# A change to a kernel

A Trainium2 kernel in Tile. Each change is traced through the code before it is run; then its result is given, and at the end why.

## The inputs

The reference program's inputs, by name, type and shape:

~~~text
x: float32 [16, 128, 256]
ctx_1024: float32 [16, 128, 128]
fside_BxSx2_0: float32 [16, 128, 2]
mask_BxS2_bf1: bool [16, 128]
L0_xattn_Wq: float32 [256, 256]
L0_xattn_Wkv: float32 [128, 512]
L0_xattn_Wout: float32 [256, 256]
L0_xattn_bout: float32 [256]
L0_ffn_Wq: float32 [256, 512]
L0_ffn_keys: float32 [4, 128, 2, 64]
L0_ffn_e_down: float32 [2048, 256]
L0_ffn_e_up: float32 [2048, 256]
L1_xattn_Wq: float32 [256, 2048]
L1_xattn_Wk: float32 [128, 1024]
L1_xattn_Wv: float32 [128, 1024]
L1_xattn_Wo: float32 [2048, 256]
L1_ffn_Wr: float32 [256, 7]
L1_ffn_br: float32 [7]
L1_ffn_gate_bias: float32 [7]
L1_ffn_Wup: float32 [7, 256, 256]
L1_ffn_bup: float32 [7, 256]
L1_ffn_Wgate: float32 [7, 256, 256]
L1_ffn_bgate: float32 [7, 256]
L1_ffn_Wdown: float32 [7, 256, 256]
L1_ffn_bdown: float32 [7, 256]
L1_ffn_Wsu: float32 [256, 256]
L1_ffn_bsu: float32 [256]
L1_ffn_Wsg: float32 [256, 256]
L1_ffn_bsg: float32 [256]
L1_ffn_Wsd: float32 [256, 256]
L1_ffn_bsd: float32 [256]
L2_xattn_Wq: float32 [256, 256]
L2_xattn_bq: float32 [256]
L2_xattn_Wk: float32 [128, 256]
L2_xattn_bk: float32 [256]
L2_xattn_Wv: float32 [128, 256]
L2_xattn_bv: float32 [256]
L2_xattn_Wkv_dca: float32 [128, 512]
L2_xattn_bkv_dca: float32 [512]
L2_xattn_qn_w: float32 [16]
L2_xattn_qn_b: float32 [16]
L2_xattn_kn_w: float32 [16]
L2_xattn_kn_b: float32 [16]
L2_xattn_kn_dca_w: float32 [16]
L2_xattn_kn_dca_b: float32 [16]
L2_xattn_Wo: float32 [256, 256]
L2_xattn_bo: float32 [256]
L2_ffn_w1: float32 [682, 256]
L2_ffn_w3: float32 [682, 256]
L2_ffn_w2: float32 [256, 682]
L3_xattn_Wq: float32 [256, 2048]
L3_xattn_Wk: float32 [128, 2048]
L3_xattn_Wv: float32 [128, 2048]
L3_xattn_Wo: float32 [2048, 256]
L3_xattn_gq: float32 [128]
L3_xattn_gk: float32 [128]
L3_ffn_gate_w: float32 [1024, 256]
L3_ffn_up_w: float32 [1024, 256]
L3_ffn_down_w: float32 [256, 1024]
~~~

## The kernel

This version passes the check below. Parts that the changes do not touch are left out, as marked.

~~~python
from contextlib import ExitStack
import concourse.bass as bass
import concourse.tile as tile
from concourse import mybir
from concourse._compat import with_exitstack
from concourse.masks import make_identity
F32 = mybir.dt.float32
U32 = mybir.dt.uint32
U8 = mybir.dt.uint8
AF = mybir.ActivationFunctionType
ALU = mybir.AluOpType
AX = mybir.AxisListType
PSUM = bass.MemoryType.PSUM
P = 128
D = 256
B = 16
# ... lines 17 to 21 left out
ROWS = {}
# ... lines 23 to 30 left out
NALL = ROWS["bkv_main"][0]
def bc(ap, axis, n):
    u = ap.unsqueeze(axis)
    shape = list(u.shape)
    shape[axis] = n
    return u.to_broadcast(shape)
class Net:
    def __init__(self, ctx, tc, a, out, nb):
        self.ctx, self.tc, self.nc, self.a, self.out, self.nb = ctx, tc, tc.nc, a, out, nb
        self.turn = 0
    def evac(self, out, in_, eng=None):
        if eng is None:
            eng = "v" if self.turn % 2 else "s"
            self.turn += 1
        if eng == "v":
            self.nc.vector.tensor_copy(out, in_)
        else:
            self.nc.scalar.copy(out, in_)
    def setup(self):
        nc, tc, ctx, a = self.nc, self.tc, self.ctx, self.a
        self.cpool = cp = ctx.enter_context(tc.tile_pool(name="const", bufs=1))
        self.wpool = ctx.enter_context(tc.tile_pool(name="weights", bufs=1))
        self.x = [cp.tile([P, D], F32, tag=f"x{b}", name=f"x{b}") for b in range(self.nb)]
        nc.sync.dma_start(out=self.x[0], in_=a["x"][0])
        self.rows = cp.tile([P, NALL], F32, tag="rows", name="rows")
        nc.scalar.dma_start(out=self.rows, in_=a["rows"][0:NALL].partition_broadcast(P))
        for b in range(1, self.nb):
# ... lines 58 to 65 stand in the diff
        self.mask16 = self.consts[:, 4:8]
        self.iota8 = self.consts[:, 8:16]
        self.ident = cp.tile([P, P], F32, tag="ident", name="ident")
        make_identity(nc, self.ident)
        self.eps5 = cp.tile([P, 1], F32, tag="eps5", name="eps5")
        nc.gpsimd.memset(self.eps5, 1e-5)
        self.mhalf = cp.tile([P, 1], F32, tag="mhalf", name="mhalf")
        nc.gpsimd.memset(self.mhalf, -0.5)
        self.eps6 = cp.tile([P, 1], F32, tag="eps6", name="eps6")
        nc.gpsimd.memset(self.eps6, 1e-6)
        self.ones = cp.tile([P, P], F32, tag="ones", name="ones")
        nc.gpsimd.memset(self.ones, 1.0)
    def row(self, name):
        at, w = ROWS[name]
        return self.rows[:, at : at + w]
    def load(self, pool, name, tag):
        src = self.a[name]
        n = src.shape[1]
        t = pool.tile([P, n], F32, tag=tag, name=f"w_{name}")
        step = 2048
        for i, at in enumerate(range(0, n, step)):
            end = min(n, at + step)
            self.nc.sync.dma_start(out=t[:, at:end], in_=src[:, at:end])
        return t
    def rsqrt_pool(self, out, var, n):
        self.nc.gpsimd.tensor_tensor(out, var, self.eps5.to_broadcast([P, n]), ALU.add)
        self.nc.gpsimd.tensor_tensor(out, out, self.mhalf.to_broadcast([P, n]), ALU.pow)
    def ln(self, pool, bs, tag="xn", rsqrt=None):
# ... lines 94 to 96 left out
        mv = pool.tile([P, n, 2], F32, tag="ln_mv", name=f"mv{bs[0]}")
        for i, b in enumerate(bs):
            nc.vector.bn_stats(out=st[:, i, :], in_=self.x[b])
            nc.vector.bn_aggr(out=mv[:, i, :], in_=st[:, i, :])
        rs = pool.tile([P, n], F32, tag="ln_rs", name=f"rs{bs[0]}")
        if rsqrt:
            rsqrt(rs, mv[:, :, 1], n)
        else:
            sd = pool.tile([P, n], F32, tag="ln_sd", name=f"sd{bs[0]}")
            nc.scalar.activation(sd, mv[:, :, 1], AF.Sqrt, bias=self.eps5)
            nc.vector.reciprocal(rs, sd)
        xn = pool.tile([P, n, D], F32, tag=tag, name=f"xn{bs[0]}")
        for i, b in enumerate(bs):
            nc.vector.tensor_scalar(
                xn[:, i, :], self.x[b], mv[:, i, 0:1], rs[:, i : i + 1], ALU.subtract, ALU.mult
            )
        return xn
    def lnT(self, pool, psum, bs, ptag="tr", rsqrt=None):
        nc = self.nc
        xn = self.ln(pool, bs, rsqrt=rsqrt)
        n = len(bs)
        xT = pool.tile([P, 2, n * P], F32, tag="xnT", name=f"xnT{bs[0]}")
        for c in range(2):
            ps = psum.tile([P, 512], F32, tag=ptag, name=f"pxT{bs[0]}_{c}")
            for i in range(n):
                nc.tensor.transpose(
                    ps[:, i * P : (i + 1) * P], xn[:, i, c * P : (c + 1) * P], self.ident
                )
            self.evac(xT[:, c, :], ps[:, : n * P])
        return xn, xT
    def groups(self, n):
        return [list(range(at, min(at + n, self.nb))) for at in range(0, self.nb, n)]
    def transposes(self, psum, src, n, name, tag="tr"):
        ps = psum.tile([P, n, P], F32, tag=tag, name=name)
        for i in range(n):
            self.nc.tensor.transpose(ps[:, i, :], src(i), self.ident)
        return ps
    def rope_tables(self):
        nc = self.nc
        n = B * 4
        with self.tc.tile_pool(name="rope", bufs=1) as pool:
            self.cosT = self.cpool.tile([P, B, 4, 2], F32, tag="cosT", name="cosT")
            self.sinT = self.cpool.tile([P, B, 4, 2], F32, tag="sinT", name="sinT")
            pos = pool.tile([P, B, 2], F32, tag="pos", name="pos")
            nc.sync.dma_start(out=pos, in_=self.a["pos"])
            ang = pool.tile([P, B, 2, 2], F32, tag="ang", name="ang")
# ... lines 143 to 145 left out
            for shift, is_cos in ((TWO_PI / 4, True), (0.0, False)):
# ... lines 147 to 149 left out
                nc.vector.tensor_scalar(k, t, 1.0 / TWO_PI, MAGIC, ALU.mult, ALU.add)
                nc.vector.tensor_scalar(k, k, MAGIC, None, ALU.subtract)
                nc.vector.scalar_tensor_tensor(t, k, -TWO_PI_HI, t, ALU.mult, ALU.add)
                nc.vector.scalar_tensor_tensor(t, k, -TWO_PI_LO, t, ALU.mult, ALU.add)
# ... lines 154 to 156 left out
                s3 = s.rearrange("p (b q) -> p b q", b=B)
# ... lines 158 to 163 left out
    def l0_attn(self, w):
        nc, tc = self.nc, self.tc
        Wq = [w[:, s * 512 : (s + 1) * 512].rearrange("p (k n) -> p k n", k=2) for s in range(2)]
        Wk = [w[:, 1024 + s * D : 1024 + (s + 1) * D] for s in range(2)]
        Wv = w[:, 1536:1792]
        Wo = w[:, 1792:2304].rearrange("p (c n) -> p c n", c=2)
        with ExitStack() as es:
            op = es.enter_context(tc.tile_pool(name="l0o", bufs=1))
            xp = es.enter_context(tc.tile_pool(name="l0x", bufs=2))
            sp = es.enter_context(tc.tile_pool(name="l0s", bufs=2))
            ep = es.enter_context(tc.tile_pool(name="l0e", bufs=3))
            mm = es.enter_context(tc.tile_pool(name="l0mm", bufs=2, space=PSUM))
            sc = es.enter_context(tc.tile_pool(name="l0sc", bufs=1, space=PSUM))
            od = es.enter_context(tc.tile_pool(name="l0od", bufs=2, space=PSUM))
# ... lines 178 to 180 left out
            self.ones_of = c0[:, 6:262].rearrange("p (g r) -> p g r", g=8)
            self.spread = c0[:, 262:518].rearrange("p (c n) -> p c n", c=2)
            self.less = op.tile([P, 2, P], F32, tag="less", name="less")
            nc.gpsimd.tensor_tensor(self.less, bc(c0[:, 0:2], 2, P), bc(self.ones, 1, 2), ALU.mult)
# ... lines 185 to 187 left out
            groups = self.groups(4)
            parts = {}
            def rotate(gi, xT):
                qT, kT = self.l0_rotate(xp, sp, mm, groups[gi], xT, Wq, Wk)
                for i, b in enumerate(groups[gi]):
                    tok = slice(i * P, (i + 1) * P)
# ... lines 194 to 199 left out
            for b in range(self.nb):
                nxt = None
                if b + 1 < self.nb:
                    if b % 4 == 1 and b // 4 + 1 < len(groups):
                        ahead = self.lnT(xp, mm, groups[b // 4 + 1], ptag="mm")[1]
# ... lines 205 to 217 left out
    def l0_rotate(self, xp, sp, mm, bs, xT, Wq, Wk):
# ... lines 219 to 223 left out
            ps = mm.tile([P, 512], F32, tag="mm", name=f"pt{g}_{k}")
# ... lines 225 to 231 left out
        cT = self.ctxT[:, g : g + len(bs), :].rearrange("p b t -> p (b t)")
        qT = xp.tile([P, 2, n], F32, tag="qT", name=f"qT{g}")
        kT = xp.tile([P, 2, n], F32, tag="kT", name=f"kT{g}")
        for c in range(2):
            cols = slice(c * P, (c + 1) * P)
# ... lines 237 to 239 left out
                    ps = mm.tile([P, 512], F32, tag="mm", name=f"p{name}{g}_{c}_{s}")
# ... lines 241 to 250 left out
    def l0_blocks(self, sp, b, qT, kT):
# ... lines 252 to 258 left out
        now["mx"] = sp.tile([P, 32], F32, tag="mx", name=f"mx{b}")
        return now
    def l0_maxima(self, sp, sc, b, c, now):
        nc = self.nc
        S = sc.tile([P, 4, 4, P], F32, tag="s", name=f"S{b}_{c}")
        for j in range(4):
            rows = slice(32 * j, 32 * j + 32)
            nc.tensor.matmul(S[:, j], now["qT"][rows, c, :], now["kbd"][rows, c], start=True, stop=True)
        mx = now["mx"].rearrange("p (g i) -> p g i", i=4)
# ... lines 268 to 274 left out
        nc.gpsimd.tensor_copy(wide, bc(now["mx"], 1, 4))
        ps = mm.tile([P, P], F32, tag="mm", name=f"pmx{b}")
# ... lines 277 to 280 left out
    def l0_values(self, mm, b, now, vpad, Wv):
        nc = self.nc
        pv = mm.tile([P, 8, 4, 8], F32, tag="mm", name=f"pv{b}")
# ... lines 284 to 287 left out
    def l0_terms(self, ep, sc, b, c, now):
# ... lines 289 to 291 left out
        for j in range(4):
            rows = slice(32 * j, 32 * j + 32)
# ... lines 294 to 296 left out
        for j in range(4):
            rows = slice(32 * j, 32 * j + 32)
            nc.tensor.matmul(flat(T[:, j]), self.less[rows, c, :], flat(now["mxbd"][rows]), start=False, stop=True)
        E = ep.tile([P, 4, 4, P], F32, tag="E", name=f"E{b}_{c}")
# ... lines 301 to 303 left out
    def l0_heads(self, od, b, c, now, vpad):
# ... lines 305 to 307 left out
        o, E = now["o"], now["E"]
# ... lines 309 to 321 left out
    def l0_out(self, sp, mm, b, now, Wo):
        nc = self.nc
        o = now["o"]
        rs = sp.tile([P, P], F32, tag="rs", name=f"rs{b}")
        nc.vector.reciprocal(rs, o[:, 2, :])
        pr = mm.tile([P, 2, P], F32, tag="mm", name=f"pr{b}")
# ... lines 328 to 331 left out
        oT = sp.tile([P, 2, P], F32, tag="oT", name=f"oT{b}")
        nc.vector.tensor_tensor(oT, o[:, 0:2, :], rw, ALU.mult)
        nc.gpsimd.tensor_tensor(self.x[b], self.x[b], self.row("bout0"), ALU.add)
        py = mm.tile([P, D], F32, tag="mm", name=f"py{b}")
# ... lines 336 to 338 left out
    def project(self, sp, tr, mm, b, o, Wo, bias):
        nc = self.nc
        pT = self.transposes(tr, lambda i: o[:, i * P : (i + 1) * P], 2, f"poT{b}")
        oT = sp.tile([P, 2, P], F32, tag="oT", name=f"oT{b}")
        nc.scalar.copy(oT, pT)
        nc.gpsimd.tensor_tensor(self.x[b], self.x[b], self.row(bias), ALU.add)
        py = mm.tile([P, D], F32, tag="mm", name=f"py{b}")
        for c in range(2):
            nc.tensor.matmul(py, oT[:, c, :], Wo[:, c, :], start=c == 0, stop=c == 1)
        nc.vector.tensor_tensor(self.x[b], py, self.x[b], ALU.add)
    def l0_ffn(self, w):
        nc, tc = self.nc, self.tc
        Wq = w[:, 0:1024].rearrange("p (c n) -> p c n", c=2)
# ... lines 352 to 354 left out
        with ExitStack() as es:
            xp = es.enter_context(tc.tile_pool(name="f0x", bufs=2))
            sp = es.enter_context(tc.tile_pool(name="f0s", bufs=2))
            gp = es.enter_context(tc.tile_pool(name="f0g", bufs=8))
            hp = es.enter_context(tc.tile_pool(name="f0h", bufs=8))
            mm = es.enter_context(tc.tile_pool(name="f0mm", bufs=4, space=PSUM))
            rp = es.enter_context(tc.tile_pool(name="f0rp", bufs=3, space=PSUM))
            yp = es.enter_context(tc.tile_pool(name="f0yp", bufs=1, space=PSUM))
# ... lines 363 to 371 left out
                ps = mm.tile([P, 4, P], F32, tag="mm", name=f"fq{b}")
# ... lines 373 to 377 left out
                qT = sp.tile([P, 4, P], F32, tag="qT", name=f"fqT{b}")
# ... lines 379 to 382 left out
                ps = mm.tile([P, 4, P], F32, tag="mm", name=f"fh{b}_{q}")
# ... lines 384 to 407 left out
                        py = yp.tile([P, D], F32, tag="py", name=f"fy{b}")
# ... lines 409 to 414 left out
        for hp in range(2):
            ps = mm.tile([P, 512], F32, tag="mm", name=f"fs{b}_{hp}")
# ... lines 417 to 480 left out
        Wq = w[:, 0:4096].rearrange("p (c n) -> p c n", c=2)
        Wk = w[:, 4096:5120]
        Wv = w[:, 5120:6144]
        Wo = w[:, 6144:10240].rearrange("p (h n) -> p h n", h=16)
        scale = 1.0 / 128.0**0.5
# ... lines 486 to 507 left out
                kT = xp.tile([P, 8, n], F32, tag="kT", name=f"kT{bs[0]}")
                for h in range(8):
                    ps = mm.tile([P, 512], F32, tag="mm", name=f"pk{bs[0]}_{h}")
                    nc.tensor.matmul(ps[:, :n], Wk[:, h * P : (h + 1) * P], cT, start=True, stop=True)
                    self.evac(kT[:, h, :], ps[:, :n])
                qT = xp.tile([P, 16, n], F32, tag="qT", name=f"qT{bs[0]}", bufs=1)
                for h in range(16):
                    ps = mm.tile([P, 512], F32, tag="mm", name=f"pq{bs[0]}_{h}")
# ... lines 516 to 524 left out
                        ps = mm.tile([P, 512], F32, tag="mm", name=f"pv{b}_{s}")
# ... lines 526 to 529 left out
                    py = pop.tile([P, D], F32, tag="py", name=f"py{b}")
                    for grp in range(4):
                        S = mm.tile([P, 4, P], F32, tag="mm", name=f"S{b}_{grp}")
# ... lines 533 to 535 left out
                        E = sp.tile([P, 4, P], F32, tag="E", name=f"E{b}_{grp}")
                        nc.vector.tensor_tensor(E, S, bc(mb[:, b, :], 1, 4), ALU.add)
                        mx = sp.tile([P, 4], F32, tag="mx", name=f"mx{b}_{grp}")
                        nc.vector.tensor_reduce(mx, E, AX.X, ALU.max)
                        nc.vector.tensor_scalar(mx, mx, -BIG / 10, -scale, ALU.max, ALU.mult)
                        rs = sp.tile([P, 4], F32, tag="rs", name=f"rs{b}_{grp}")
# ... lines 542 to 551 left out
    def attend(self, sp, tr, pvp, py, b, grp, E, v, share, Wo):
        nc = self.nc
        pT = self.transposes(tr, lambda i: E[:, i, :], 4, f"pT{b}_{grp}")
        eT = sp.tile([P, 4, P], F32, tag="eT", name=f"eT{b}_{grp}")
        nc.vector.tensor_copy(eT, pT)
        po = pvp.tile([P, 4, P], F32, tag="po", name=f"po{b}_{grp}")
        for j in range(0, 4, share):
            nc.tensor.matmul(
                po[:, j : j + share, :].rearrange("p h q -> p (h q)"),
                v(4 * grp + j),
                eT[:, j : j + share, :].rearrange("p h q -> p (h q)"),
                start=True,
                stop=True,
            )
        oT = sp.tile([P, 4, P], F32, tag="oT", name=f"oT{b}_{grp}")
        self.evac(oT, po)
        for j in range(4):
            h = 4 * grp + j
            nc.tensor.matmul(py, oT[:, j, :], Wo[:, h, :], start=h == 0, stop=h == 15)
    def l1_ffn(self, w):
        nc, tc = self.nc, self.tc
        W = w[:, 0:12288].rearrange("p (e m c n) -> p e m c n", e=8, m=3, c=2)
# ... lines 574 to 576 left out
        with ExitStack() as es:
            op = es.enter_context(tc.tile_pool(name="f1o", bufs=1))
            xp = es.enter_context(tc.tile_pool(name="f1x", bufs=2))
            sp = es.enter_context(tc.tile_pool(name="f1s", bufs=2))
            tr = es.enter_context(tc.tile_pool(name="f1tr", bufs=2, space=PSUM))
# ... lines 582 to 584 left out
            groups = self.groups(4)
            ahead = self.lnT(xp, tr, groups[0])
            for gi, bs in enumerate(groups):
                _, xT = ahead
                if gi + 1 < len(groups):
                    ahead = self.lnT(xp, tr, groups[gi + 1])
                nb, n = len(bs), len(bs) * P
                probs = self.route(sp, mm, bs, xT, Wr)
                pT = tr.tile([8, 4, P], F32, tag="tr", name=f"prT{bs[0]}")
# ... lines 594 to 598 left out
                    ps = mm.tile([P, 512], F32, tag="mm", name=f"pbd{b}")
# ... lines 600 to 604 left out
                        ps = mm.tile([P, 512], F32, tag="mm", name=f"pu{bs[0]}_{e}_{m}")
# ... lines 606 to 612 left out
                        ps = mm.tile([P, 512], F32, tag="mm", name=f"pg{bs[0]}_{e}_{m}")
# ... lines 614 to 621 left out
                            ps = mm.tile([P, 2, D], F32, tag="mm", name=f"pd{b}_{e}")
# ... lines 623 to 630 left out
    def route(self, sp, mm, bs, xT, Wr):
        nc = self.nc
        g0, nb = bs[0], len(bs)
        small = lambda tag, dt=F32: sp.tile([P, nb, 8], dt, tag=tag, name=f"{tag}{g0}")
        ps = mm.tile([P, 4, 8], F32, tag="mm", name=f"pr{g0}")
# ... lines 636 to 669 left out
    def l2_attn(self, w):
        nc, tc = self.nc, self.tc
        Wq = w[:, 0:512].rearrange("p (c n) -> p c n", c=2)
        Wm = w[:, 512:1024]
        Wd = w[:, 1024:1536]
        Wo = w[:, 1536:2048].rearrange("p (c n) -> p c n", c=2)
        with ExitStack() as es:
            op = es.enter_context(tc.tile_pool(name="l2o", bufs=1))
            xp = es.enter_context(tc.tile_pool(name="l2x", bufs=2))
            sp = es.enter_context(tc.tile_pool(name="l2s", bufs=3))
            mm = es.enter_context(tc.tile_pool(name="l2mm", bufs=3, space=PSUM))
            tr = es.enter_context(tc.tile_pool(name="l2tr", bufs=3, space=PSUM))
            pvp = es.enter_context(tc.tile_pool(name="l2pv", bufs=2, space=PSUM))
# ... lines 683 to 690 left out
            ):
                for name, part in ((main, slice(0, 112)), (dca, slice(112, P))):
                    at, width = ROWS[name]
# ... lines 694 to 698 left out
            groups = self.groups(2)
            ahead = self.lnT(xp, tr, groups[0])
            for gi, bs in enumerate(groups):
                _, xT = ahead
                if gi + 1 < len(groups):
                    ahead = self.lnT(xp, tr, groups[gi + 1])
                nb = len(bs)
                qk = xp.tile([P, nb, 2, 16, 16], F32, tag="qk", name=f"qk{bs[0]}")
                v = xp.tile([P, nb, D], F32, tag="v", name=f"v{bs[0]}")
                for i, b in enumerate(bs):
                    pq = mm.tile([P, 512], F32, tag="mm", name=f"pq{b}")
# ... lines 710 to 716 left out
                    pk = mm.tile([P, 512], F32, tag="mm", name=f"pk{b}")
# ... lines 718 to 726 left out
    def norm_heads(self, sp, bs, qk, nw, nbi):
        nc = self.nc
        nb = len(bs)
# ... lines 730 to 735 left out
        sq = sp.tile([P, n, 16], F32, tag="nsq", name=f"nsq{bs[0]}", bufs=1)
# ... lines 737 to 739 left out
        nc.scalar.activation(r, r, AF.Sqrt, bias=self.eps6, scale=1.0 / 16)
# ... lines 741 to 745 left out
    def l2_batch(self, sp, mm, tr, pvp, b, qk, v, Wo):
        nc = self.nc
        qkf = qk.rearrange("p t h d -> p (t h d)")
        ps = self.transposes(tr, lambda i: qkf[:, i * P : (i + 1) * P], 4, f"pqkT{b}")
        qT = sp.tile([P, 2, P], F32, tag="qT", name=f"qT{b}", bufs=2)
        nc.scalar.copy(qT, ps[:, 0:2, :])
        kbd = sp.tile([P, 2, 4, P], F32, tag="kbd", name=f"kbd{b}", bufs=2)
        for c in range(2):
            nc.vector.tensor_tensor(kbd[:, c], bc(ps[:, 2 + c, :], 1, 4), bc(self.mask16, 2, P), ALU.mult)
        po = pvp.tile([P, 16, 16], F32, tag="po", name=f"po{b}")
        sets = (slice(0, 112), slice(112, P))
        for grp in range(4):
            c, j = grp // 2, grp % 2
            rows = slice(64 * j, 64 * j + 64)
            S = mm.tile([P, 4, P], F32, tag="mm", name=f"S{b}_{grp}")
            nc.tensor.matmul(
                S.rearrange("p h k -> p (h k)"),
                qT[rows, c, :],
                kbd[rows, c].rearrange("p h k -> p (h k)"),
# ... lines 765 to 767 left out
            mx = sp.tile([P, 2, 4], F32, tag="mx", name=f"mx{b}_{grp}")
            E = sp.tile([P, 4, P], F32, tag="E", name=f"E{b}_{grp}")
            for s, keys in enumerate(sets):
                nc.vector.tensor_reduce(mx[:, s, :], S[:, :, keys], AX.X, ALU.max)
            for s, keys in enumerate(sets):
                nc.vector.tensor_tensor(
                    E[:, :, keys], S[:, :, keys], bc(mx[:, s, :], 2, keys.stop - keys.start), ALU.subtract
                )
            nc.scalar.activation(E, E, AF.Exp, scale=0.25)
            rs = sp.tile([P, 2, 4], F32, tag="rs", name=f"rs{b}_{grp}")
            for s, keys in enumerate(sets):
                nc.vector.tensor_reduce(rs[:, s, :], E[:, :, keys], AX.X, ALU.add)
            nc.vector.reciprocal(rs, rs)
            for s, keys in enumerate(sets):
                nc.gpsimd.tensor_tensor(
                    E[:, :, keys], E[:, :, keys], bc(rs[:, s, :], 2, keys.stop - keys.start), ALU.mult
                )
            pT = self.transposes(tr, lambda i: E[:, i, :], 4, f"pT{b}_{grp}")
            eT = sp.tile([P, 4, P], F32, tag="eT", name=f"eT{b}_{grp}")
            nc.scalar.copy(eT, pT)
            for i in range(4):
                h = 4 * grp + i
                nc.tensor.matmul(po[:, h, :], eT[:, i, :], v[:, h * 16 : (h + 1) * 16], start=True, stop=True)
        o = sp.tile([P, D], F32, tag="o", name=f"o{b}")
        nc.scalar.copy(o, po.rearrange("p h d -> p (h d)"))
        self.project(sp, tr, mm, b, o, Wo, "bo2")
    def ternary(self, pool, psum, w, cols, parts, count):
        nc = self.nc
        n = len(cols)
        ab = pool.tile([P, n], F32, tag="ab", name=f"ab{cols[0][0]}")
        nc.gpsimd.memset(ab, 0.0)
        for i, ((at, end), p) in enumerate(zip(cols, parts)):
            nc.vector.tensor_reduce(ab[:p, i : i + 1], w[:p, at:end], AX.X, ALU.add, apply_absolute_value=True)
        tot = pool.tile([P, 1], F32, tag="tot", name=f"tot{cols[0][0]}")
        nc.vector.tensor_reduce(tot, ab, AX.X, ALU.add)
        ps = psum.tile([P, 512], F32, tag="mm", name=f"ptot{cols[0][0]}")
        nc.tensor.matmul(ps[:, 0:1], self.ones, tot, start=True, stop=True)
        s = pool.tile([P, 3], F32, tag="s", name=f"s{cols[0][0]}")
# ... lines 806 to 808 left out
        for i, ((at, end), p) in enumerate(zip(cols, parts)):
            W = w[:p, at:end]
            hi = pool.tile([P, end - at], F32, tag="hi", name=f"hi{at}")[:p]
            lo = pool.tile([P, end - at], F32, tag="lo", name=f"lo{at}")[:p]
            nc.vector.tensor_scalar(hi, W, s[:p, 1:2], s[:p, 0:1], ALU.is_gt, ALU.mult)
            nc.vector.tensor_scalar(lo, W, s[:p, 2:3], s[:p, 0:1], ALU.is_lt, ALU.mult)
            nc.vector.tensor_tensor(hi, hi, lo, ALU.subtract)
            nc.vector.tensor_tensor(hi, hi, W, ALU.subtract)
            nc.vector.tensor_tensor(W, W, hi, ALU.add)
    def l2_ffn(self, w):
# ... lines 819 to 821 left out
        chunks = [(at, min(P, H - at)) for at in range(0, H, P)]
        NC = len(chunks)
        with ExitStack() as es:
            xp = es.enter_context(tc.tile_pool(name="f2x", bufs=2))
            sp = es.enter_context(tc.tile_pool(name="f2s", bufs=2))
            tr = es.enter_context(tc.tile_pool(name="f2tr", bufs=2, space=PSUM))
            mm = es.enter_context(tc.tile_pool(name="f2mm", bufs=6, space=PSUM))
            groups = self.groups(4)
            ahead = self.lnT(xp, tr, groups[0])
            self.ternary(sp, mm, w, [(0, 2 * H)], [P], H * D)
            self.ternary(sp, mm, w, [(2 * H, 4 * H)], [P], H * D)
            o2 = 4 * H
            self.ternary(
                sp, mm, w, [(o2, o2 + 5 * D), (o2 + 5 * D, o2 + 6 * D)], [P, chunks[-1][1]], H * D
# ... lines 836 to 838 left out
            W2 = w[:, o2 : o2 + 6 * D].rearrange("p (k n) -> p k n", k=6)
            for gi, bs in enumerate(groups):
                _, xT = ahead
                if gi + 1 < len(groups):
                    ahead = self.lnT(xp, tr, groups[gi + 1])
                n = len(bs) * P
                gT = xp.tile([P, NC, n], F32, tag="gT", name=f"gT{bs[0]}")
                for k, (at, m) in enumerate(chunks):
                    p1 = mm.tile([P, 512], F32, tag="mm", name=f"p1_{bs[0]}_{k}")
                    p3 = mm.tile([P, 512], F32, tag="mm", name=f"p3_{bs[0]}_{k}")
                    for ps, Wx in ((p1, W1), (p3, W3)):
                        for c in range(2):
                            nc.tensor.matmul(
                                ps[:m, :n], Wx[:, c, at : at + m], xT[:, c, :], start=c == 0, stop=c == 1
                            )
                    nc.scalar.activation(gT[:m, k, :], p1[:m, :n], AF.Silu)
                    nc.vector.tensor_tensor(gT[:m, k, :], p3[:m, :n], gT[:m, k, :], ALU.mult)
                for i, b in enumerate(bs):
                    py = mm.tile([P, 512], F32, tag="mm", name=f"py{b}")
                    for k, (at, m) in enumerate(chunks):
                        nc.tensor.matmul(
                            py[:, :D], gT[:m, k, i * P : (i + 1) * P], W2[:m, k, :], start=k == 0, stop=k == NC - 1
                        )
                    nc.vector.tensor_tensor(self.x[b], py[:, :D], self.x[b], ALU.add)
    def l3_attn(self, w):
# ... lines 864 to 961 stand in the diff
        t3 = t.rearrange("p (k j) -> p k j", j=32)
        sc = pool.tile([P, nblk], F32, tag=f"{tag}sc", name=f"{tag}sc")
        nc.vector.tensor_reduce(sc, t3, AX.X, ALU.max, apply_absolute_value=True)
        nc.vector.tensor_scalar(sc, sc, 1.0 / 448.0, 1e-30, ALU.mult, ALU.max)
        rc = pool.tile([P, nblk], F32, tag=f"{tag}rc", name=f"{tag}rc")
        nc.vector.reciprocal(rc, sc)
        nc.vector.tensor_tensor(t3, t3, bc(rc, 2, 32), ALU.mult)
        m = pool.tile([P, n], F32, tag=f"{tag}m", name=f"{tag}m")
        nc.vector.tensor_scalar(m.bitcast(U32), t.bitcast(U32), 0x7F800000, None, ALU.bitwise_and)
        nc.vector.tensor_scalar(m, m, 2.0**-6, 1.5 * 2.0**20, ALU.max, ALU.mult)
        nc.vector.tensor_tensor(t, t, m, ALU.add)
        nc.vector.tensor_tensor(t, t, m, ALU.subtract)
        nc.gpsimd.tensor_tensor(t3, t3, bc(sc, 2, 32), ALU.mult)
    def l3_ffn(self, w):
        nc, tc = self.nc, self.tc
        with ExitStack() as es:
            op = es.enter_context(tc.tile_pool(name="f3o", bufs=1))
            xp = es.enter_context(tc.tile_pool(name="f3x", bufs=2))
            sp = es.enter_context(tc.tile_pool(name="f3s", bufs=2))
            tr = es.enter_context(tc.tile_pool(name="f3tr", bufs=3, space=PSUM))
            mm = es.enter_context(tc.tile_pool(name="f3mm", bufs=4, space=PSUM))
            W = [op.tile([P, 2, 1024], F32, tag=f"W{m}", name=f"W{m}") for m in range(2)]
            W.append(op.tile([P, 8, D], F32, tag="W2", name="W2"))
            for m in range(3):
                for q in range(2):
                    cols = w[:, m * 2048 + q * 1024 : m * 2048 + (q + 1) * 1024]
                    self.quantize(sp, cols, 32, "h")
                for r in range(0, 16, 4):
                    ps = self.transposes(
                        tr, lambda j: w[:, m * 2048 + (r + j) * P : m * 2048 + (r + j + 1) * P], 4, f"pW{m}_{r}"
                    )
                    if m < 2:
                        out = W[m][:, :, (r // 2) * P : (r // 2 + 2) * P].rearrange("p c (o k) -> p o c k", o=2)
                        self.evac(out, ps.rearrange("p (o c) k -> p o c k", o=2))
                    else:
                        o, k = r // 8, r % 8
                        self.evac(W[2][:, k : k + 4, o * P : (o + 1) * P], ps)
            for bs in self.groups(4):
                xn = self.ln(xp, bs)
                for i, b in enumerate(bs):
                    xq = xn[:, i, :]
                    self.quantize(sp, xq, 8, "x")
                    ps = self.transposes(tr, lambda j: xq[:, j * P : (j + 1) * P], 2, f"pxq{b}")
                    xT = sp.tile([P, 2, P], F32, tag="xT", name=f"xqT{b}")
                    nc.scalar.copy(xT, ps)
                    h = sp.tile([P, 1024], F32, tag="h", name=f"h{b}")
                    for s in range(2):
                        cols = slice(s * 512, (s + 1) * 512)
                        pg = mm.tile([P, 512], F32, tag="mm", name=f"pg{b}_{s}")
                        pu = mm.tile([P, 512], F32, tag="mm", name=f"pu{b}_{s}")
                        for ps, m in ((pg, 0), (pu, 1)):
                            for c in range(2):
                                nc.tensor.matmul(ps, xT[:, c, :], W[m][:, c, cols], start=c == 0, stop=c == 1)
                        nc.scalar.activation(h[:, cols], pg, AF.Silu)
                        nc.vector.tensor_tensor(h[:, cols], pu, h[:, cols], ALU.mult)
                    self.quantize(sp, h, 32, "h")
                    hT = sp.tile([P, 8, P], F32, tag="hT", name=f"hT{b}")
                    for s in range(2):
                        ps = self.transposes(tr, lambda j: h[:, (4 * s + j) * P : (4 * s + j + 1) * P], 4, f"phT{b}_{s}")
                        nc.scalar.copy(hT[:, 4 * s : 4 * s + 4, :], ps)
                    py = mm.tile([P, 512], F32, tag="mm", name=f"py{b}")
                    for k in range(8):
                        nc.tensor.matmul(py[:, :D], hT[:, k, :], W[2][:, k, :], start=k == 0, stop=k == 7)
                    nc.vector.tensor_tensor(self.x[b], py[:, :D], self.x[b], ALU.add)
                    nc.sync.dma_start(out=self.out[b], in_=self.x[b])
    def run(self):
        tc = self.tc
        self.setup()
        plan = [
            ("w_l0", "even", [self.l0_attn]), ("w_f0", "odd", [self.l0_ffn]),
            ("w_l1", "even", [self.l1_attn]), ("w_f1", "odd", [self.l1_ffn]),
            ("w_l2", "even", [self.l2_attn, self.l2_ffn]),
            ("w_l3", "odd", [self.l3_attn]), ("w_f3", "even", [self.l3_ffn]),
        ]
        loaded = []
        pools = [None, self.wpool]
        for i, (_, _, stages) in enumerate(plan):
            if i == 0:
                with tc.tile_pool(name="w0", bufs=1) as pool:
                    loaded = [self.load(pool, *plan[0][:2]), self.load(self.wpool, *plan[1][:2])]
                    self.rope_tables()
                    self.l0_attn(loaded[0])
                pools[0] = self.ctx.enter_context(tc.tile_pool(name="weights0", bufs=1))
            else:
                for stage in stages:
                    stage(loaded[i])
            if i + 2 < len(plan):
                loaded.append(self.load(pools[i % 2], *plan[i + 2][:2]))
@with_exitstack
def tile_net(ctx: ExitStack, tc: tile.TileContext, a, out, nb=B):
    Net(ctx, tc, a, out, nb).run()
def pack(np, i):
    def rows(w):
        k = w.shape[0] // P
        return w.reshape(k, P, w.shape[1]).transpose(1, 0, 2).reshape(P, -1)
    cat = lambda *x: np.ascontiguousarray(np.concatenate(x, axis=1))
    o = {}
    o["x"] = np.ascontiguousarray(i["x"])
    o["ctxT"] = np.ascontiguousarray(i["ctx_1024"].transpose(2, 0, 1).reshape(P, B * P))
    o["pos"] = np.ascontiguousarray(i["fside_BxSx2_0"].transpose(1, 0, 2))
    o["mask"] = np.ascontiguousarray(i["mask_BxS2_bf1"]).view(np.uint8).reshape(B * P)
    swap = np.arange(D) ^ 1
    wk0 = i["L0_xattn_Wkv"][:, :D]
    o["w_l0"] = cat(
        rows(i["L0_xattn_Wq"]), rows(i["L0_xattn_Wq"][:, swap]), wk0, wk0[:, swap],
        i["L0_xattn_Wkv"][:, D:], rows(i["L0_xattn_Wout"]),
    )
    r = np.arange(P) % 32
    j = np.arange(P) // 32
    c0 = np.zeros((P, 518), np.float32)
    for c in range(2):
# ... lines 1073 to 1075 left out
    for k in range(8):
        c, q = k // 4, k % 4
        c0[:, 6 + 32 * k + k : 6 + 32 * k + 32 : 8] = 1.0
        for g in range(4):
            at = 262 + c * P + 32 * g + 8 * q
            c0[32 * g + k, at : at + 8] = 1.0
    o["c0"] = c0
    kb = np.zeros((2, 64, 4, 2, P), np.float32)
    for s in range(2):
        kb[s, :, :, s, :] = i["L0_ffn_keys"][:, :, s, :].transpose(2, 0, 1)
    o["w_f0"] = cat(
        rows(i["L0_ffn_Wq"]), kb.reshape(P, 4 * 2 * P), rows(i["L0_ffn_e_down"].T), rows(i["L0_ffn_e_up"])
    )
    o["w_l1"] = cat(rows(i["L1_xattn_Wq"]), i["L1_xattn_Wk"], i["L1_xattn_Wv"], rows(i["L1_xattn_Wo"]))
    w1 = []
    for e in range(7):
        w1 += [rows(i["L1_ffn_Wup"][e]), rows(i["L1_ffn_Wgate"][e]), rows(i["L1_ffn_Wdown"][e])]
    w1 += [rows(i["L1_ffn_Wsu"]), rows(i["L1_ffn_Wsg"]), rows(i["L1_ffn_Wsd"]), rows(i["L1_ffn_Wr"])]
    for e, s in (("L1_ffn_bup", "L1_ffn_bsu"), ("L1_ffn_bgate", "L1_ffn_bsg")):
        both = np.concatenate([i[e], i[s][None]], axis=0)
        w1.append(both.reshape(8, 2, P).transpose(2, 0, 1).reshape(P, 16))
    o["w_f1"] = cat(*w1)
    o["bdown"] = np.ascontiguousarray(np.concatenate([i["L1_ffn_bdown"], i["L1_ffn_bsd"][None]], axis=0))
    def by_kind(kv):
        s = kv.shape[:-1]
        return kv.reshape(*s, 16, 2, 16).swapaxes(-3, -2).reshape(*s, 512)
    Wm = by_kind(np.concatenate([i["L2_xattn_Wk"], i["L2_xattn_Wv"]], axis=1))
    bm = by_kind(np.concatenate([i["L2_xattn_bk"], i["L2_xattn_bv"]]))
    w2t = np.zeros((6 * P, D), np.float32)
    w2t[:682] = i["L2_ffn_w2"].T
    o["w_l2"] = cat(
# ... lines 1107 to 1113 stand in the diff
        ("bout0", i["L0_xattn_bout"]), ("br", i["L1_ffn_br"]), ("gbias", i["L1_ffn_gate_bias"]),
        ("bq2", i["L2_xattn_bq"]), ("qn_w", i["L2_xattn_qn_w"]), ("kn_w", i["L2_xattn_kn_w"]),
        ("qn_b", i["L2_xattn_qn_b"]), ("kn_b", i["L2_xattn_kn_b"]), ("bo2", i["L2_xattn_bo"]),
        ("bkv_main", bm), ("bkv_dca", i["L2_xattn_bkv_dca"]),
        ("knd_w", i["L2_xattn_kn_dca_w"]), ("knd_b", i["L2_xattn_kn_dca_b"]),
# ... lines 1119 to 1125 stand in the diff
    c[ch, 4 + (ch % 64) // 16] = 1.0
    c[:, 8:16] = np.arange(8)
    o["consts"] = c
    return o
def kernel(**inputs):
    import numpy as np
    import concourse.bacc as bacc
    from concourse.bass_utils import run_bass_kernel_spmd as run
    arrays = pack(np, {k: np.asarray(v) for k, v in inputs.items()})
    nc = bacc.Bacc("TRN2", target_bir_lowering=False, num_devices=1)
    a = {
        k: nc.dram_tensor(f"in_{k}", v.shape, mybir.dt.from_np(v.dtype), kind="ExternalInput").ap()
        for k, v in arrays.items()
    }
    out = nc.dram_tensor("out", (B, P, D), F32, kind="ExternalOutput").ap()
    with tile.TileContext(nc) as tc:
        tile_net(tc, a, out)
    r = run(nc, [{f"in_{k}": v for k, v in arrays.items()}], core_ids=[0])
    return r.results[0]["out"]
~~~

## The check

Each version is built for the chip and then run in the instruction-level simulator with its race detector on. The run must end, and the outputs must be finite and agree with the reference within bounds. A version can fail by a data race, a semaphore race, a deadlock, NaN or inf, wrong values, a read of memory that it has not written, or a refusal by the build. The simulator fills memory that was never written with NaN and refuses most reads of bytes that still belong to an earlier tile. Tile gives a tile its slot at its first write; tiles of one tag take their slots in the order in which the code first writes them, while other ready work may be reordered; a deadlock over slots is found when the kernel is built.

## Change 1, to the kernel above

~~~diff
--- before.py
+++ after.py
@@ -58,8 +58,6 @@
             nc.sync.dma_start(out=self.x[b], in_=a["x"][b])
         self.ctxT = cp.tile([P, B, P], F32, tag="ctxT", name="ctxT")
         nc.scalar.dma_start(out=self.ctxT, in_=a["ctxT"].rearrange("p (b t) -> p b t", b=B))
-        self.colv = cp.tile([P, 2], F32, tag="colv", name="colv")
-        nc.scalar.dma_start(out=self.colv, in_=a["colv"])
         self.consts = cp.tile([P, 16], F32, tag="consts", name="consts")
         nc.scalar.dma_start(out=self.consts, in_=a["consts"])
         self.mask8 = self.consts[:, 0:4]
@@ -864,98 +862,157 @@
         nc, tc = self.nc, self.tc
         Wq = w[:, 0:4096].rearrange("p (c n) -> p c n", c=2)
         Wk = w[:, 4096:6144]
-        Wv = w[:, 6144:8192]
+        WvT = w[:, 6144:8192].rearrange("p (h c) -> p h c", h=16)
         Wo = w[:, 8192:12288].rearrange("p (h n) -> p h n", h=16)
         scale = 1.0 / 128.0**0.5
         with ExitStack() as es:
             op = es.enter_context(tc.tile_pool(name="l3o", bufs=1))
             xp = es.enter_context(tc.tile_pool(name="l3x", bufs=2))
-            sp = es.enter_context(tc.tile_pool(name="l3s", bufs=3))
-            mm = es.enter_context(tc.tile_pool(name="l3mm", bufs=2, space=PSUM))
-            tr = es.enter_context(tc.tile_pool(name="l3tr", bufs=2, space=PSUM))
-            pvp = es.enter_context(tc.tile_pool(name="l3pv", bufs=2, space=PSUM))
+            hp = es.enter_context(tc.tile_pool(name="l3h", bufs=6))
+            sp = es.enter_context(tc.tile_pool(name="l3s", bufs=2))
+            mm = es.enter_context(tc.tile_pool(name="l3mm", bufs=4, space=PSUM))
+            tr = es.enter_context(tc.tile_pool(name="l3tr", bufs=1, space=PSUM))
+            pvp = es.enter_context(tc.tile_pool(name="l3pv", bufs=1, space=PSUM))
             pop = es.enter_context(tc.tile_pool(name="l3po", bufs=1, space=PSUM))
-            gg = op.tile([P, 1], F32, tag="gg", name="gg")
-            nc.vector.tensor_tensor(gg, self.colv[:, 0:1], self.colv[:, 1:2], ALU.mult)
+            ssp = es.enter_context(tc.tile_pool(name="l3ss", bufs=1, space=PSUM))
+            ctx = op.tile([P, B, P], F32, tag="ctx", name="ctx")
+            nc.scalar.dma_start(out=ctx, in_=self.a["ctx"].rearrange("p (b c) -> p b c", b=B))
+            c3 = op.tile([P, 132], F32, tag="c3", name="c3")
+            nc.scalar.dma_start(out=c3, in_=self.a["c3"])
+            ones_of = c3[:, 0:128].rearrange("p (r n) -> p r n", r=4)
+            gains = op.tile([P, 2, P], F32, tag="gains", name="gains")
+            nc.scalar.dma_start(
+                out=gains.rearrange("p t d -> p (t d)"), in_=self.a["gains"].partition_broadcast(P)
+            )
+            nc.vector.tensor_tensor(gains[:, 0], gains[:, 0], gains[:, 1], ALU.mult)
+            spread = op.tile([P, 4, P], F32, tag="spread", name="spread")
+            nc.vector.tensor_tensor(spread, bc(gains[:, 0], 1, 4), bc(c3[:, 128:132], 2, P), ALU.mult)
+            for h in range(0, 16, 2):
+                ps = mm.tile([P, 2, D], F32, tag="mm", name=f"pw{h}")
+                for k in range(2):
+                    nc.tensor.matmul(ps[:, k], WvT[:, h + k], Wo[:, h + k], start=True, stop=True)
+                self.evac(Wo[:, h : h + 2], ps)
             groups = self.groups(2)
-            ahead = self.lnT(xp, tr, groups[0])
+            def squares(r, n):
+                at = 6144 + r % 2 * 1024
+                return w[:, at : at + 4 * n].rearrange("p (j n) -> p j n", j=4)
+            def project(gi):
+                bs = groups[gi]
+                g, nb, n = bs[0], len(bs), len(bs) * P
+                cT = self.ctxT[:, g : g + nb, :].rearrange("p b t -> p (b t)")
+                xT = self.lnT(xp, tr, bs, rsqrt=self.rsqrt_pool)[1]
+                yield
+                ps_ss = ssp.tile([P, n], F32, tag="ss", name=f"pssk{g}")
+                ks, qs = [], []
+                for r in range(4):
+                    k = hp.tile([P, 4, n], F32, tag="k", name=f"k{g}_{r}")
+                    sq = squares(r, n)
+                    for j in range(0, 4, 2):
+                        ps = mm.tile([P, 2, n], F32, tag="mm", name=f"pk{g}_{r}_{j}")
+                        for l in range(2):
+                            h = 4 * r + j + l
+                            nc.tensor.matmul(ps[:, l], Wk[:, h * P : (h + 1) * P], cT, start=True, stop=True)
+                        nc.scalar.copy(k[:, j : j + 2], ps)
+                        nc.gpsimd.tensor_tensor(sq[:, j : j + 2], k[:, j : j + 2], k[:, j : j + 2], ALU.mult)
+                    for j in range(4):
+                        nc.tensor.matmul(
+                            ps_ss[32 * j : 32 * j + 32, :], ones_of[:, r, :], sq[:, j], start=r == 0, stop=r == 3
+                        )
+                    ks.append(k)
+                    if r % 2:
+                        yield
+                rT = sp.tile([P, n], F32, tag="rT", name=f"rT{g}", bufs=1)
+                nc.vector.tensor_scalar(rT, ps_ss, 1.0 / P, 1e-5, ALU.mult, ALU.add)
+                nc.gpsimd.tensor_tensor(rT, rT, self.mhalf.to_broadcast([P, n]), ALU.pow)
+                ps_ss = ssp.tile([P, n], F32, tag="ss", name=f"pssq{g}")
+                for r in range(4):
+                    q = hp.tile([P, 4, n], F32, tag="q", name=f"q{g}_{r}")
+                    sq = squares(r, n)
+                    for j in range(0, 4, 2):
+                        ps = mm.tile([P, 2, n], F32, tag="mm", name=f"pq{g}_{r}_{j}")
+                        for l in range(2):
+                            h = 4 * r + j + l
+                            for c in range(2):
+                                nc.tensor.matmul(
+                                    ps[:, l], Wq[:, c, h * P : (h + 1) * P], xT[:, c, :], start=c == 0, stop=c == 1
+                                )
+                        nc.vector.tensor_copy(q[:, j : j + 2], ps)
+                        nc.scalar.activation(sq[:, j : j + 2], ps, AF.Square)
+                    for j in range(4):
+                        nc.tensor.matmul(
+                            ps_ss[32 * j : 32 * j + 32, :], ones_of[:, r, :], sq[:, j], start=r == 0, stop=r == 3
+                        )
+                    qs.append(q)
+                    if r % 2 == 0:
+                        pb = [mm.tile([P, 2, n], F32, tag="mm", name=f"pb{g}_{r}_{j}") for j in range(4)]
+                        for l in range(2):
+                            for j in range(4):
+                                rows = slice(32 * j, 32 * j + 32)
+                                nc.tensor.matmul(
+                                    pb[j][:, l], spread[rows, r + l, :], rT[rows, :], start=True, stop=True
+                                )
+                        for l in range(2):
+                            for j in range(4):
+                                kk = ks[r + l][:, j]
+                                nc.vector.tensor_tensor(kk, pb[j][:, l], kk, ALU.mult)
+                    yield
+                sT = sp.tile([P, n], F32, tag="sT", name=f"sT{g}", bufs=1)
+                nc.vector.tensor_scalar(sT, ps_ss, 1.0 / P, 1e-5, ALU.mult, ALU.add)
+                nc.gpsimd.tensor_tensor(sT, sT, self.mhalf.to_broadcast([P, n]), ALU.pow)
+                ps = tr.tile([P, nb, 4, 32], F32, tag="tr", name=f"psT{g}")
+                for i in range(nb):
+                    nc.tensor.transpose(
+                        ps[:, i].rearrange("p j r -> p (j r)"), sT[:, i * P : (i + 1) * P], self.ident
+                    )
+                sc = sp.tile([P, nb, 2, 4, 4], F32, tag="sc", name=f"sc{g}")
+                for s, f in enumerate((scale, -scale)):
+                    nc.vector.tensor_scalar_mul(
+                        sc[:, :, s], ps[:, :, :, 0:4].rearrange("p i j r -> p i r j"), f
+                    )
+                result[gi] = (ks, qs, sc)
+                yield
+            result = {}
+            for _ in project(0):
+                pass
             for gi, bs in enumerate(groups):
-                _, xT = ahead
-                if gi + 1 < len(groups):
-                    ahead = self.lnT(xp, tr, groups[gi + 1])
-                nb, n = len(bs), len(bs) * P
-                pss = pop.tile([P, nb, 16], F32, tag="pss", name=f"pss{bs[0]}")
-                qT = op.tile([P, 16, n], F32, tag="qT", name=f"qT{bs[0]}")
-                for h in range(16):
-                    ps = mm.tile([P, 512], F32, tag="mm", name=f"pq{bs[0]}_{h}")
-                    for c in range(2):
-                        nc.tensor.matmul(
-                            ps[:, :n], Wq[:, c, h * P : (h + 1) * P], xT[:, c, :], start=c == 0, stop=c == 1
-                        )
-                    nc.vector.tensor_copy(qT[:, h, :], ps[:, :n])
-                    sq = sp.tile([P, n], F32, tag="sq", name=f"sq{bs[0]}_{h}", bufs=2)
-                    nc.scalar.activation(sq, ps[:, :n], AF.Square)
-                    for i in range(nb):
-                        nc.tensor.matmul(
-                            pss[:, i, h : h + 1], sq[:, i * P : (i + 1) * P], self.ones[:, 0:1], start=True, stop=True
-                        )
-                ss = sp.tile([P, 2, nb, 16], F32, tag="ss", name=f"ss{bs[0]}", bufs=2)
-                nc.vector.tensor_copy(ss[:, 0], pss)
-                k = op.tile([P, nb, 16, P], F32, tag="k", name=f"k{bs[0]}")
-                for i, b in enumerate(bs):
-                    for s in range(4):
-                        cols = slice(s * 512, (s + 1) * 512)
-                        heads = slice(4 * s, 4 * s + 4)
-                        ps = mm.tile([P, 4, P], F32, tag="mm", name=f"pk{b}_{s}")
-                        nc.tensor.matmul(
-                            ps.rearrange("p h d -> p (h d)"), self.ctxT[:, b, :], Wk[:, cols], start=True, stop=True
-                        )
-                        nc.vector.tensor_copy(k[:, i, heads, :], ps)
-                        sq = sp.tile([P, 4, P], F32, tag="E", name=f"sqk{b}_{s}")
-                        nc.scalar.activation(sq, ps, AF.Square)
-                        nc.vector.tensor_reduce(ss[:, 1, i, heads], sq, AX.X, ALU.add)
-                nc.scalar.activation(ss, ss, AF.Sqrt, bias=self.eps5, scale=1.0 / P)
-                nc.vector.reciprocal(ss, ss)
-                qs = sp.tile([P, 2, nb, 16], F32, tag="qs", name=f"qs{bs[0]}", bufs=2)
-                nc.vector.tensor_scalar_mul(qs[:, 0], ss[:, 0], scale)
-                nc.vector.tensor_scalar_mul(qs[:, 1], ss[:, 0], -scale)
-                for i in range(nb):
-                    nc.gpsimd.tensor_tensor(k[:, i], k[:, i], bc(ss[:, 1, i, :], 2, P), ALU.mult)
+                ks, qs, sc = result.pop(gi)
+                more = project(gi + 1) if gi + 1 < len(groups) else iter(())
                 for i, b in enumerate(bs):
                     tok = slice(i * P, (i + 1) * P)
-                    kT = op.tile([P, 16, P], F32, tag="kT", name=f"kT{b}")
-                    v = op.tile([P, 16, P], F32, tag="v", name=f"v{b}")
-                    for s in range(4):
-                        heads = slice(4 * s, 4 * s + 4)
-                        ps = self.transposes(tr, lambda j: k[:, i, 4 * s + j, :], 4, f"pkT{b}_{s}")
-                        nc.vector.tensor_scalar_mul(kT[:, heads, :], ps, gg)
-                        ps = mm.tile([P, 4, P], F32, tag="mm", name=f"pv{b}_{s}")
-                        nc.tensor.matmul(
-                            ps.rearrange("p h d -> p (h d)"), self.ctxT[:, b, :], Wv[:, s * 512 : (s + 1) * 512],
-                            start=True, stop=True,
-                        )
-                        nc.scalar.copy(v[:, heads, :], ps)
                     py = pop.tile([P, D], F32, tag="py", name=f"py{b}")
-                    for grp in range(4):
-                        S = mm.tile([P, 4, P], F32, tag="mm", name=f"S{b}_{grp}")
+                    for r in range(4):
+                        S = mm.tile([P, 4, P], F32, tag="mm", name=f"S{b}_{r}")
                         for j in range(4):
-                            h = 4 * grp + j
-                            nc.tensor.matmul(S[:, j, :], qT[:, h, tok], kT[:, h, :], start=True, stop=True)
-                        mx = sp.tile([P, 4], F32, tag="mx", name=f"mx{b}_{grp}")
+                            nc.tensor.matmul(S[:, j, :], qs[r][:, j, tok], ks[r][:, j, tok], start=True, stop=True)
+                        mx = sp.tile([P, 4], F32, tag="mx", name=f"mx{b}_{r}", bufs=4)
                         nc.vector.tensor_reduce(mx, S, AX.X, ALU.max)
-                        nc.vector.tensor_tensor(mx, mx, qs[:, 1, i, 4 * grp : 4 * grp + 4], ALU.mult)
-                        rs = sp.tile([P, 4], F32, tag="rs", name=f"rs{b}_{grp}")
-                        E = sp.tile([P, 4, P], F32, tag="E", name=f"E{b}_{grp}")
+                        nc.vector.tensor_tensor(mx, mx, sc[:, i, 1, r], ALU.mult)
+                        rs = sp.tile([P, 4], F32, tag="rs", name=f"rs{b}_{r}", bufs=4)
+                        E = sp.tile([P, 4, P], F32, tag="E", name=f"E{b}_{r}", bufs=3)
                         for j in range(4):
-                            h = 4 * grp + j
                             nc.scalar.activation(
-                                E[:, j, :], S[:, j, :], AF.Exp, bias=mx[:, j : j + 1], scale=qs[:, 0, i, h : h + 1],
+                                E[:, j, :], S[:, j, :], AF.Exp, bias=mx[:, j : j + 1], scale=sc[:, i, 0, r, j : j + 1],
                                 accum_out=rs[:, j : j + 1],
                             )
                         nc.vector.reciprocal(rs, rs)
                         nc.gpsimd.tensor_tensor(E, E, bc(rs, 2, P), ALU.mult)
-                        self.attend(sp, tr, pvp, py, b, grp, E, lambda h: v[:, h, :], 1, Wo)
+                        next(more, None)
+                        pT = self.transposes(tr, lambda j: E[:, j, :], 4, f"pT{b}_{r}")
+                        eT = sp.tile([P, 4, P], F32, tag="eT", name=f"eT{b}_{r}")
+                        nc.vector.tensor_copy(eT, pT)
+                        po = pvp.tile([P, 4, P], F32, tag="po", name=f"po{b}_{r}")
+                        nc.tensor.matmul(
+                            po.rearrange("p h q -> p (h q)"), ctx[:, b, :], eT.rearrange("p h q -> p (h q)"),
+                            start=True, stop=True,
+                        )
+                        oT = sp.tile([P, 4, P], F32, tag="oT", name=f"oT{b}_{r}")
+                        self.evac(oT, po)
+                        for j in range(4):
+                            h = 4 * r + j
+                            nc.tensor.matmul(py, oT[:, j, :], Wo[:, h, :], start=h == 0, stop=h == 15)
                     nc.vector.tensor_tensor(self.x[b], py, self.x[b], ALU.add)
+                for _ in more:
+                    pass
     def quantize(self, pool, t, nblk, tag):
         nc = self.nc
         n = nblk * 32
@@ -1107,7 +1164,8 @@
         rows(i["L2_xattn_Wq"]), Wm, i["L2_xattn_Wkv_dca"], rows(i["L2_xattn_Wo"]),
         rows(i["L2_ffn_w1"].T), rows(i["L2_ffn_w3"].T), rows(w2t),
     )
-    o["w_l3"] = cat(rows(i["L3_xattn_Wq"]), i["L3_xattn_Wk"], i["L3_xattn_Wv"], rows(i["L3_xattn_Wo"]))
+    wvT = i["L3_xattn_Wv"].reshape(P, 16, P).transpose(2, 1, 0).reshape(P, 16 * P)
+    o["w_l3"] = cat(rows(i["L3_xattn_Wq"]), i["L3_xattn_Wk"], wvT, rows(i["L3_xattn_Wo"]))
     o["w_f3"] = cat(rows(i["L3_ffn_gate_w"]), rows(i["L3_ffn_up_w"]), rows(i["L3_ffn_down_w"]))
     row = np.zeros(NROW, np.float32)
     for name, v in (
@@ -1119,7 +1177,13 @@
     ):
         row[ROWS[name][0] : ROWS[name][0] + len(v)] = v
     o["rows"] = row
-    o["colv"] = np.ascontiguousarray(np.stack([i["L3_xattn_gq"], i["L3_xattn_gk"]], axis=1))
+    o["gains"] = np.concatenate([i["L3_xattn_gq"], i["L3_xattn_gk"]]).astype(np.float32)
+    o["ctx"] = np.ascontiguousarray(i["ctx_1024"].transpose(1, 0, 2).reshape(P, B * P))
+    c3 = np.zeros((P, 132), np.float32)
+    for r in range(4):
+        c3[:, 32 * r + r] = 1.0
+        c3[np.arange(P) % 32 == r, 128 + r] = 1.0
+    o["c3"] = c3
     c = np.zeros((P, 16), np.float32)
     ch = np.arange(P)
     c[ch, (ch % 32) // 8] = 1.0
~~~

### Trace

1. Inventory of the diff.
- `setup`: the `colv` tile and its DMA are gone.
- `l3_attn` header: `Wv` becomes `WvT`. Pool `hp` (bufs=6) is new, and `sp` drops to 2. PSUM pools are now mm 4, tr 1, pvp 1, pop 1, ssp 1.
- New tiles `ctx`, `c3`, `gains`, `spread`. A loop over head pairs writes WvT·Wo back into `Wo` through tag `mm`.
- `squares` reuses columns 6144..8191 of `w` as scratch.
- The generator `project(gi)` yields `xT` work, four `k` tiles, four `q` tiles, `rT`, `sT` and `sc`.
- Attention loop: S, exp, `next(more, None)`, transposes, `po` through `ctx`, `py`.
- `pack`: `wvT`, `gains`, `ctx`, `c3` replace `colv`.

2. PSUM space. `mm`: [P,2,256] or [P,4,128] F32 is 2048 B, one bank, times 4. `tr`, `po`, `py` and `ss` take one bank each. The total is 8 of 8 banks, which fits.

3. SBUF space, bytes per partition.
- `l3o`: 8192+544+1024+2048 = 11808.
- `l3x`: (2048+2048+64+32+32)×2 = 8448.
- `l3h`: two tags × 6 × 4096 = 49152.
- `l3s`: rT 1024, sT 1024, sc 512, mx 128, rs 128, E 6144, eT 4096, oT 4096 = 17152.
- The stage sums to 86560.
- The odd weights slot is about 49344 (from `w_f1`), the even slot 40960 (from `w_l1`), and constants about 30 KB, if the left-out `ROWS` widths follow the pack order.
- The whole is about 207 KB against 224−16, about 208 KiB. It appears to fit, with part of the sum resting on left-out lines (`ROWS` among them).

4. Folding of Wv into Wo. `WvT[:, h+k]` is [d, c] and `Wo[:, h+k]` is [d, n], so the product is [c, n] = Wv_h·Wo_h. The pack line `reshape(P, 16, P).transpose(2, 1, 0)` gives [d, h, c], which matches. `self.evac(Wo[:, h : h + 2], ps)` overwrites `Wo` only after both matmuls have read those heads; it reads `ps`, so it follows them. Each half of `ps` is a complete group, and `start=True` on the second half clears bits, not data.

5. Sum-of-squares bank. `ps_ss[32 * j : 32 * j + 32, :]` gives each j its own 32-partition quadrant. The Trainium skill's PSUM page says `first_mm` clears per bank × written quadrant, so j=1's start at r=0 leaves j=0's group alone. `c3[:, 32*r + r] = 1.0` makes `ones_of[:, r, :]` hit row r of each quadrant. All 32 rows are written, the others with zero, so `rT` is finite everywhere. Heads are h = 4r+j at partition 32j+r, and `c3[p%32==r, 128+r]` selects that row in `spread`. These agree.

6. The `pb` row tiles. Contraction rows 32j..32j+31 for different j write `pb[0]`..`pb[3]`, four different banks. No two row tiles share a bank. All four slots of `mm` are needed, and the earlier `pq` tiles are evacuated by then without help from a later instruction, so long as the `q` slot is free.

7. Scratch in `w`. The write to `squares(r, n)` alternates between 6144 and 7168, each 4n = 1024 columns, ending at 8192. It overlaps `WvT`, whose readers are earlier and tracked, and stays off `Wo` at 8192.

8. Operand legality. `gpsimd.tensor_tensor(sq, k, k)` reads SBUF only, and `rT`'s pow runs in place in SBUF. DVE reads at most one PSUM tensor in `kk` and in `x`. GpSimd has no PSUM operand.

9. Slots of tag `k`. One call of `project` makes four `k` tiles, and there are 6 slots. `for _ in project(0)` fills slots 0..3 with k0_0..k0_3. The next generator is advanced once per (i, r):
- call 1 (i=0, r=0): lnT.
- call 2 (i=0, r=1): k2_0 and k2_1 (g=2), taking slots 4 and 5; `if r % 2: yield`.
- call 3 (i=0, r=2): k2_2 and k2_3.
- calls 4..7: q r=0..3.
- call 8: sT, sc.

At call 3 no slot is free. k2_2 needs a release of k0_0. Is k0_0 finished? Its reader is `nc.tensor.matmul(S[:, j, :], qs[r][:, j, tok], ks[r][:, j, tok], ...)`. That runs at r=0 for i=0, which is done, and again at r=0 for i=1, which the code writes after call 3. So k0_0 is still held.

10. Could the scheduler move S of batch 1, r=0 ahead, since other ready work may be reordered? S is an `mm` tile, and first writes within tag `mm` keep code order. After S0_2 the order is: pk2_2_0, pk2_2_2, pk2_3_0, pk2_3_2 (four tiles, call 3), then S0_3, then S1_0 (with the q-phase `pq` and `pb` tiles of call 4 between them). Each `pk` is released by its readers; the only one is `nc.scalar.copy(k[:, j : j + 2], ps)`. For pk2_2_0 that copy is the first write of k2_2, which waits for the slot of k0_0. pk2_2_2 goes into the same tile. pk2_3_0 and pk2_3_2 go into k2_3, which comes after k2_2 in tag order. All four tiles therefore hold the four `mm` banks and none is released.

11. S0_3 finds no bank, so neither it nor S1_0 can be written. The chain closes: k2_2 waits for the release of k0_0; k0_0 waits for S1_0's matmuls; S1_0 waits for `mm` slots behind the four `pk` tiles; those wait for the copies into k2_2 and k2_3. No choice of order among ready work opens it. Even with fewer `pk` tiles placed, S1_0 may not pass the remaining ones in tag order.

12. Tag `q` for comparison. q2_0 and q2_1 take slots 4 and 5 in calls 4 and 5. q2_2 comes at call 6 (i=1, r=1), after S1_0 read q0_0, and q2_3 at call 7 after S1_1 read q0_1. Six slots suffice there. The same count for `k`, which arrives in the first batch of the group, is two short.

13. `tr` with one slot: lnT, pT and psT are each evacuated by instructions that need nothing later. `ss` with one slot: pssk is read into rT before pssq is written. Neither adds a cycle.

14. Weighing. Arithmetic, banks and operands look sound, and SBUF is tight but appears to fit. The cycle in steps 9 to 11 arises at the first group's third advance of the generator, on every schedule, with 16 batches in eight groups of two. Such a cycle over slots should be found when the kernel is built, before any value is computed. The forecast is a deadlock.

Verdict before the run: it deadlocks (chance of passing: 4 in 100).

### Result

The version deadlocked.

~~~text
DeadlockException: Deadlock detected!
Tile xn8_16410 (needed by I-16411, InstTensorScalarPtr from kernel.py::108) is waiting for a slot of tag 'xn' of pool 'l3x' (bufs=2); all of that tag's slots are held by xn4_15484, xn6_15947.
Tile mv12_17328 (needed by I-17330, InstBNStatsAggregate from kernel.py::98) is waiting for a slot of tag 'ln_mv' of pool 'l3x' (bufs=2); all of that tag's slots are held by mv10_16865, mv8_16402.
Tile k2_2_15126 (needed by I-15130, InstTensorCopy from kernel.py::915) is waiting for a slot of tag 'k' of pool 'l3h' (bufs=6); all of that tag's slots are held by k0_0_14806, k0_1_14821, k0_2_14836, k0_3_14851, k2_0_15065, k2_1_15080.
Tile S0_3_15171 (needed by I-15172, InstMatmult from kernel.py::986) is waiting for a slot of tag 'mm' of pool 'l3mm' (bufs=4); all of that tag's slots are held by pk2_2_0_15127, pk2_2_2_15132, pk2_3_0_15142, pk2_3_2_15147.
If the tiles on a line above must be live at the same time, raise bufs= for their tag or give some of them another tag.
  line 1205, in kernel: with tile.TileContext(nc) as tc:
~~~

## Trying a fix

Steps 9 to 11 found it: k2_2 waits behind six k tiles, and S0_3 behind pk2_2_0 to pk2_3_2. Code order needs eight k slots but only five q slots; a single-buffered l3x pays for the rest. The xn8 and mv12 lines are followers.

~~~diff
--- before.py
+++ after.py
@@ -868,5 +868,5 @@
         with ExitStack() as es:
             op = es.enter_context(tc.tile_pool(name="l3o", bufs=1))
-            xp = es.enter_context(tc.tile_pool(name="l3x", bufs=2))
+            xp = es.enter_context(tc.tile_pool(name="l3x", bufs=1))
             hp = es.enter_context(tc.tile_pool(name="l3h", bufs=6))
             sp = es.enter_context(tc.tile_pool(name="l3s", bufs=2))
@@ -906,5 +906,5 @@
                 ks, qs = [], []
                 for r in range(4):
-                    k = hp.tile([P, 4, n], F32, tag="k", name=f"k{g}_{r}")
+                    k = hp.tile([P, 4, n], F32, tag="k", name=f"k{g}_{r}", bufs=8)
                     sq = squares(r, n)
                     for j in range(0, 4, 2):
@@ -927,5 +927,5 @@
                 ps_ss = ssp.tile([P, n], F32, tag="ss", name=f"pssq{g}")
                 for r in range(4):
-                    q = hp.tile([P, 4, n], F32, tag="q", name=f"q{g}_{r}")
+                    q = hp.tile([P, 4, n], F32, tag="q", name=f"q{g}_{r}", bufs=5)
                     sq = squares(r, n)
                     for j in range(0, 4, 2):
~~~

Eight k slots hold two whole groups. For q, call 4 takes the fifth slot, and calls 5 to 7 each follow the S matmuls that free one. The layer norm of one group ends before the next starts, and its xT is last read in call 7. By step 3's sizes l3h gains 4096 bytes and l3x gives back 4224, so space does not grow. The remaining risk is a fault the deadlock hid. Chance of passing: 85 in 100.

The patched version passed the check.

The pass confirms that the patch cures the fault: eight `k` slots cover the code order, and five `q` slots with a single-buffered `l3x` suffice. No run tested a hunk alone, and the patched version was not run on a chip. The 4224 bytes count an `ln` tile from left-out lines. Given up are one spare `q` slot and overlap between layer norms; making the last two `k` tiles at an advance that follows the matmuls of S1_0 and S1_1 is another possible fix, which no run tried.

## Why change 1 failed

The check supplies the deciding rule: tiles of one tag are first written in code order, while other ready work may be reordered. A tile may wait for a slot whose last reader stands later in the code only if that reader can run without waiting for the tile. Here the reader, S1_0's matmuls, could not, because the `pk` tiles stand ahead of S1_0 in tag `mm`. Before the change no generator built the next group's keys between the steps of the current one. `k`, `kT` and `v` were made and read within their own group or batch, so each release preceded the next first write.

On a chip. The build stops while the instructions are being ordered, so no program exists and nothing reaches a chip.

The trace in hindsight. The forecast was right. Step 9 decided it by laying the generator's advances against the `k` slots, and steps 10 and 11 closed the cycle through the `mm` banks; the message confirms its holders and waiters. Step 12's verdict on `q` holds and is generous: call 5 already follows the matmuls of S1_0, so five slots are enough, as the patched version shows. Step 3's total rested partly on left-out lines. The pass supports it to within the 128 bytes that, by step 3's sizes, the patched version needs less. The trace left out the waits on `xn` and `ln_mv`. It named no second fault, and the run showed none.

To carry over. When a generator builds the next group's tiles between the current group's steps, count per tag the tiles live at each advance against `bufs`, taking the last reader of the old tiles in code order. Where the count exceeds `bufs`, check whether that reader can run without the stalled tile; here it could not, because the stalled producer's PSUM tiles stood ahead of it in the tag they share.
